# A change to a kernel

A Trainium2 kernel in Tile for eight cores. Each change is traced through the code before it is run; then its result is given, and at the end why.

## The inputs

From the reference program:

~~~python
kernel_name = 'mk_seq_postln_d1_jaxref_r8_4d3ddc'
~~~

The reference program's inputs, by name, type and shape, before any split over the cores:

~~~text
L0_attn_x: bfloat16 [16, 512, 128]
L0_attn_Wq: bfloat16 [128, 128]
L0_attn_Wk: bfloat16 [128, 128]
L0_attn_Wv: bfloat16 [128, 128]
L0_attn_Wo: bfloat16 [128, 128]
L0_attn_bo: bfloat16 [128]
L0_ffn_gamma: bfloat16 [128]
L0_ffn_beta: bfloat16 [128]
L0_ffn_Wg: bfloat16 [8, 128]
L0_ffn_W1: bfloat16 [8, 128, 512]
L0_ffn_b1: bfloat16 [8, 512]
L0_ffn_W2: bfloat16 [8, 512, 128]
L0_ffn_b2: bfloat16 [8, 128]
~~~

## The kernel

This version passes the check below.

~~~python
from contextlib import ExitStack
import ml_dtypes
import numpy as np
import concourse.bass as bass
import concourse.tile as tile
from concourse import mybir
from concourse.libnrt import (
    PhysicalAddress,
    get_dma_mask_from_physical,
    logical_to_physical_core_id,
)
BF = mybir.dt.bfloat16
F32 = mybir.dt.float32
ALU = mybir.AluOpType
ACT = mybir.ActivationFunctionType
AX = mybir.AxisListType
ET = mybir.EngineType
_N_CORES = 8
EPS = 1e-5
NB, S, D = 2, 512, 128
H, HD = 16, 8
E, F = 8, 512
def input_shard_spec():
    return {"L0_attn_x": (("core_a", "core_b", "hbm"), None, None)}
def _const_tables():
    p = np.arange(128)
    ident = np.eye(128, dtype=np.float32)
    maskv = (p[:, None] // 32 == np.arange(32)[None, :] // 8).astype(np.float32)
    tri = (np.arange(32)[None, :] >= p[:, None] % 32).astype(np.float32)
    maskk = np.repeat(((p[:, None] % 32) // 8 == np.arange(4)[None, :]), 32, axis=1).astype(np.float32)
    return np.concatenate([ident, maskk, maskv, tri], axis=1).astype(ml_dtypes.bfloat16)
UNITS = [[0]] + [[i, 16 - i] for i in range(1, 8)] + [[8]]
STEPS = [(kbs, pr) for kbs in UNITS for pr in range(2)]
SCALE = float(1.0 / np.sqrt(8.0))
def kernel(tc: tile.TileContext, ins: dict, outs: list) -> None:
    nc = tc.nc
    cbf_d = nc.inline_tensor(_const_tables(), name="cbf")
    with ExitStack() as ctx:
        _body(tc, nc, ctx, ins, outs[0], cbf_d)
def _body(tc, nc, ctx, ins, out, cbf_d):
    x = ins["L0_attn_x"]
    V, P, A, T = nc.vector, nc.gpsimd, nc.scalar, nc.tensor
    const = ctx.enter_context(tc.sbuf_pool(name="const", bufs=1))
    work = ctx.enter_context(tc.sbuf_pool(name="work", bufs=2))
    ptp = ctx.enter_context(tc.sbuf_pool(name="ptp", bufs=9))
    hp = ctx.enter_context(tc.sbuf_pool(name="hp", bufs=3))
    drp = ctx.enter_context(tc.tile_pool(name="drp", bufs=2, space=bass.MemoryType.DRAM))
    ps_m = ctx.enter_context(tc.psum_pool(name="ps_m", bufs=2))
    actx = ctx.enter_context(ExitStack())
    ps_sc = actx.enter_context(tc.psum_pool(name="ps_sc", bufs=2, reuse_waits="tile"))
    ps_nd = actx.enter_context(tc.psum_pool(name="ps_nd", bufs=1, reuse_waits="tile"))
    ctx.enter_context(tc.manual_schedule())
    x_sb = [const.tile([128, 4, D], BF, name=f"x_sb{b}") for b in range(NB)]
    cbf = const.tile([128, 320], BF, name="cbf_sb")
    wq = const.tile([128, 128], BF, name="wq")
    wk = const.tile([128, 128], BF, name="wk")
    wv = const.tile([128, 128], BF, name="wv")
    wo = const.tile([128, 128], BF, name="wo")
    nc.sync.dma_start(out=x_sb[0][:], in_=x[0].rearrange("(p t) d -> p t d", t=4))
    A.dma_start(out=cbf[:], in_=cbf_d[:])
    nc.sync.dma_start(out=wk[:], in_=ins["L0_attn_Wk"][:])
    A.dma_start(out=wq[:], in_=ins["L0_attn_Wq"][:])
    nc.sync.dma_start(out=wv[:], in_=ins["L0_attn_Wv"][:])
    nc.sync.dma_start(out=x_sb[1][:], in_=x[1].rearrange("(p t) d -> p t d", t=4))
    nc.sync.dma_start(out=wo[:], in_=ins["L0_attn_Wo"][:])
    ident = cbf[:, 0:128]
    maskk = cbf[:, 128:256].rearrange("p (j c) -> p j c", j=4)
    maskv = cbf[:, 256:288]
    tri = cbf[:, 288:320]
    dummy = const.tile([128, 512], BF, name="dummy")
    V.memset(dummy[:], 0.0)
    warm = const.tile([128, 1], F32, name="warm")
    V.memset(warm[:], 0.0)
    A.activation(warm[:], warm[:], ACT.Tanh)
    A.activation(warm[:], warm[:], ACT.Exp)
    nhalf = const.tile([128, 8], F32, name="nhalf")
    P.memset(nhalf[:], -0.5)
    bo_bc = const.tile([128, D], BF, name="bo_bc")
    P.dma_start(out=bo_bc[:], in_=ins["L0_attn_bo"][:].partition_broadcast(128))
    gam = const.tile([128, 1], BF, name="gam")
    bet = const.tile([128, 1], BF, name="bet")
    P.dma_start(out=gam[:], in_=ins["L0_ffn_gamma"][:].rearrange("(d o) -> d o", o=1))
    P.dma_start(out=bet[:], in_=ins["L0_ffn_beta"][:].rearrange("(d o) -> d o", o=1))
    wg = const.tile([8, 128], BF, name="wg")
    P.dma_start(out=wg[:], in_=ins["L0_ffn_Wg"][:])
    b1sb = const.tile([32, 128], BF, name="b1sb")
    P.dma_start(out=b1sb[:], in_=ins["L0_ffn_b1"].rearrange("e (c p) -> (e c) p", p=128))
    b2sb = const.tile([8, 128], BF, name="b2sb")
    P.dma_start(out=b2sb[:], in_=ins["L0_ffn_b2"][:])
    w1 = const.tile([128, E, F], BF, name="w1")
    w2 = const.tile([128, E, 4, D], BF, name="w2")
    for e in range(0, E, 2):
        nc.sync.dma_start(out=w1[:, e:e + 2, :], in_=ins["L0_ffn_W1"][e:e + 2].rearrange("e d f -> d e f"))
        nc.sync.dma_start(out=w2[:, e:e + 2], in_=ins["L0_ffn_W2"][e:e + 2].rearrange("e (c p) d -> p e c d", p=128))
    xb = [const.tile([128, 4, D], F32, name=f"xb{b}") for b in range(NB)]
    qt = [const.tile([128, S], BF, name=f"qt{b}") for b in range(NB)]
    xt = [const.tile([128, S], BF, name=f"xt{b}") for b in range(NB)]
    kbd = [const.tile([128, 16, 4, 32], BF, name=f"kbd{b}") for b in range(NB)]
    vbd = [const.tile([128, 16, 4, 32], BF, name=f"vbd{b}") for b in range(NB)]
    wgt = const.tile([128, 8], BF, name="wgt")
    b1t = const.tile([128, 32], F32, name="b1t")
    gt = [const.tile([128, 4, 8], F32, name=f"gt{b}") for b in range(NB)]
    x2 = [const.tile([128, 4, D], F32, name=f"x2{b}") for b in range(NB)]
    xnt = [const.tile([128, S], BF, name=f"xnt{b}") for b in range(NB)]
    acc = [const.tile([128, 4, D], F32, name=f"acc{b}") for b in range(NB)]
    attnT = [const.tile([128, 16, 32], BF, name=f"attnT{b}") for b in range(NB)]
    mine = [const.tile([128, 4, D], BF, name=f"mine{b}") for b in range(NB)]
    recv = [const.tile([128, _N_CORES, 4, D], BF, name=f"recv{b}") for b in range(NB)]
    def prep_small():
        t = ps_m.tile([128, 512], BF, name="misc")
        T.transpose(t[:, 0:8], wg[:], ident[0:8, 0:8])
        T.transpose(t[:, 8:40], b1sb[:], ident[0:32, 0:32])
        V.tensor_copy(out=wgt[:], in_=t[:, 0:8])
        V.tensor_copy(out=b1t[:], in_=t[:, 8:40])
    def prep_xt(b):
        t = ps_m.tile([128, 4, 128], BF, name="misc")
        for i in range(4):
            T.transpose(t[:, i], x_sb[b][:, i, :], ident)
        V.tensor_copy(out=xt[b][:].rearrange("d (p t) -> d t p", t=4), in_=t[:])
    kt = [const.tile([128, 16, 32], BF, name=f"kt{b}") for b in range(NB)]
    def evac(eng, o, i):
        if eng is A:
            A.copy(out=o, in_=i)
        else:
            eng.tensor_copy(out=o, in_=i)
    def prep_k(b, eng):
        t = ps_m.tile([128, 512], F32, name="misc")
        T.matmul(t[:], wk[:], xt[b][:], start=True, stop=True)
        evac(eng, kt[b][:].rearrange("p k c -> p (k c)"), t[:])
    def prep_kbd(b, k4, eng):
        eng.tensor_tensor(out=kbd[b][:, k4 * 4:k4 * 4 + 4], in0=kt[b][:, k4 * 4:k4 * 4 + 4].unsqueeze(2).to_broadcast([128, 4, 4, 32]),
                          in1=maskk.unsqueeze(1).to_broadcast([128, 4, 4, 32]), op=ALU.mult)
    def prep_q(b, eng):
        t = ps_m.tile([128, 512], F32, name="misc")
        T.matmul(t[:], wq[:], xt[b][:], start=True, stop=True)
        evac(eng, qt[b][:], t[:])
    def prep_v(b, k4):
        t = ps_m.tile([128, 512], F32, name="misc")
        for i in range(4):
            kb = k4 * 4 + i
            for j in range(4):
                T.matmul(t[32 * j:32 * j + 32, i * 128:(i + 1) * 128], xt[b][:, kb * 32:kb * 32 + 32], wv[:],
                         start=True, stop=True, skip_group_check=True)
        V.tensor_tensor(out=vbd[b][:, k4 * 4:k4 * 4 + 4].rearrange("p k g c -> p (k g) c"),
                        in0=t[:].rearrange("p (a c) -> p a c", c=32),
                        in1=maskv.unsqueeze(1).to_broadcast([128, 16, 32]), op=ALU.mult)
    sct, ptt, ndt = {}, {}, {}
    def wid(kbs):
        return sum(512 - 32 * kb for kb in kbs)
    def att_s(b, n):
        kbs, pr = STEPS[n]
        sc = ps_sc.tile([128, 2, 512], F32, name="sc")
        c0 = 0
        for kb in kbs:
            w = 512 - 32 * kb
            for gi in range(2):
                g = pr * 2 + gi
                T.matmul(sc[:, gi, c0:c0 + w], kbd[b][32 * g:32 * g + 32, kb].rearrange("p j c -> p (j c)"),
                         qt[b][32 * g:32 * g + 32, 32 * kb:512], start=True, stop=True)
            c0 += w
        pt = ptp.tile([128, 2, 512], BF, name="pt")
        A.activation(pt[:, :, 0:c0], sc[:, :, 0:c0], ACT.Exp, scale=SCALE)
        ptt[b, n] = pt
    def att_tri(b, n):
        kbs, pr = STEPS[n]
        pt = ptt[b, n]
        c0 = 0
        for kb in kbs:
            V.tensor_tensor(out=pt[:, :, c0:c0 + 32], in0=pt[:, :, c0:c0 + 32],
                            in1=tri.unsqueeze(1).to_broadcast([128, 2, 32]), op=ALU.mult)
            c0 += 512 - 32 * kb
    def att_pv(b, u):
        kbs = UNITS[u]
        pts = [ptt.pop((b, 2 * u + pr)) for pr in range(2)]
        if b not in ndt:
            ndt[b] = [ps_nd.tile([128, S], F32, name=f"nd{i}") for i in range(2)]
        if u and not (b == 0 and 3 <= u <= 6):
            for g in range(4):
                T.matmul(ndt[b][0][32 * g:32 * g + 32, 0:320], dummy[:, 0:32], dummy[:, 0:320], start=False, stop=False,
                         skip_group_check=True)
        c0 = 0
        for kb in kbs:
            w = 512 - 32 * kb
            for half in range(2):
                for g in range(4):
                    dn = half ^ (g // 2)
                    lhs = maskv if dn else vbd[b][:, kb, g, :]
                    T.matmul(ndt[b][dn][32 * g:32 * g + 32, 32 * kb:512], lhs, pts[g // 2][:, g % 2, c0:c0 + w],
                             start=kb == 0, stop=kb == 8, skip_group_check=True)
            c0 += w
    rect, att_t, scr = {}, {}, {}
    def att_norm(b):
        num, den = ndt[b]
        dt_ = work.tile([128, 16, 4, 8], F32, name="dent")
        rc = work.tile([128, 16, 4], F32, name="rc")
        rec = work.tile([128, S], F32, name="rec")
        at = work.tile([128, 16, 32], BF, name="at")
        scr[b] = drp.tile([128, S], BF, name="scr")
        V.transpose(dt_[:].rearrange("p k j d -> p (k j d)"), den[:])
        V.reciprocal(rc[:], dt_[:, :, :, 0])
        V.transpose(rec[:].rearrange("p (k j d) -> p k j d", j=4, d=8), rc[:].unsqueeze(3).to_broadcast([128, 16, 4, 8]))
        yield
        V.tensor_tensor(out=at[:].rearrange("p i q -> p q i"), in0=num[:].rearrange("p (q i) -> p q i", i=16),
                        in1=rec[:].rearrange("p (q i) -> p q i", i=16), op=ALU.mult)
        nc.sync.dma_start(out=scr[b][:], in_=at[:].rearrange("p i q -> p (i q)"))
        src = scr[b][:].rearrange("(h d) (q c) -> d q h c", d=8, c=32)
        for i in range(8):
            eng = P if i % 3 == 2 else nc.sync
            eng.dma_start(out=attnT[b][i::8], in_=src[i])
        yield
    xdone, accd = set(), set()
    def ffn_pre(b):
        pj = ps_m.tile([128, 4, D], F32, name="misc")
        av = attnT[b][:].rearrange("p h c -> p (h c)")
        for t in range(4):
            T.matmul(pj[:, t], av[:, t::4], wo[:], start=True, stop=True)
        z = work.tile([128, 4, D], F32, name="z")
        V.tensor_tensor(out=z[:], in0=pj[:], in1=xb[b][:], op=ALU.add)
        st = work.tile([128, 4, 6], F32, name="st")
        mv = work.tile([128, 4, 2], F32, name="mv")
        for i in range(4):
            V.bn_stats(st[:, i], z[:, i])
        yield
        for i in range(4):
            V.bn_aggr(mv[:, i], st[:, i])
        vv = work.tile([128, 2, 4], F32, name="vv")
        V.tensor_scalar(vv[:, 0], mv[:, :, 1], EPS, None, op0=ALU.add)
        V.tensor_scalar(vv[:, 1], mv[:, :, 1], 1.0 + EPS, EPS * EPS, op0=ALU.mult, op1=ALU.add)
        rr = work.tile([128, 2, 4], F32, name="rr")
        for k in (1, 0):
            P.tensor_tensor(out=rr[:, k], in0=vv[:, k], in1=nhalf[:, 0:4], op=ALU.pow)
        r1x2 = work.tile([128, 4], F32, name="r1x2")
        P.tensor_scalar(r1x2[:], rr[:, 0], 2.0, None, op0=ALU.mult)
        for i in range(4):
            P.tensor_scalar(x2[b][:, i], z[:, i], mv[:, i, 0:1], r1x2[:, i:i + 1], op0=ALU.subtract, op1=ALU.mult)
        yield
        yield
        xh = work.tile([128, 4, D], BF, name="xh")
        for i in range(4):
            V.tensor_scalar(xh[:, i], z[:, i], mv[:, i, 0:1], rr[:, 1, i:i + 1], op0=ALU.subtract, op1=ALU.mult)
        yield
        t = ps_m.tile([128, 512], BF, name="misc")
        for i in range(4):
            T.transpose(t[:, i * 128:(i + 1) * 128], xh[:, i, :], ident)
        V.tensor_scalar(xnt[b][:], t[:], gam[:], bet[:], op0=ALU.mult, op1=ALU.add)
        xdone.add(b)
        yield
        yield
        lg = ps_m.tile([128, 4, 8], F32, name="misc")
        for i in range(4):
            T.matmul(lg[:, i], xnt[b][:, i * 128:(i + 1) * 128], wgt[:], start=True, stop=True)
        lgs = work.tile([128, 4, 8], F32, name="lgs")
        V.tensor_copy(out=lgs[:], in_=lg[:])
        m8 = work.tile([128, 4, 8], F32, name="m8")
        for i in range(4):
            V.max(m8[:, i], lgs[:, i])
        ex = work.tile([128, 4, 8], F32, name="ex")
        V.tensor_tensor(out=ex[:], in0=lgs[:], in1=m8[:, :, 0:1].to_broadcast([128, 4, 8]), op=ALU.subtract)
        msk = work.tile([128, 4, 8], F32, name="msk")
        V.tensor_tensor(out=msk[:], in0=lgs[:], in1=m8[:, :, 1:2].to_broadcast([128, 4, 8]), op=ALU.is_ge)
        yield
        yield
        A.activation(ex[:], ex[:], ACT.Tanh, scale=0.5)
        yield
        V.tensor_scalar(ex[:], ex[:], -1.0, 1.0, op0=ALU.mult, op1=ALU.add)
        V.reciprocal(ex[:], ex[:])
        V.tensor_scalar(ex[:], ex[:], 2.0, -1.0, op0=ALU.mult, op1=ALU.add)
        zs = work.tile([128, 4], F32, name="zs")
        V.tensor_reduce(zs[:], ex[:], axis=AX.X, op=ALU.add)
        V.tensor_tensor(out=ex[:], in0=ex[:], in1=msk[:], op=ALU.mult)
        ts = work.tile([128, 4], F32, name="ts")
        V.tensor_reduce(ts[:], ex[:], axis=AX.X, op=ALU.add)
        V.scalar_tensor_tensor(ts[:], zs[:], 1e-9, ts[:], op0=ALU.mult, op1=ALU.add)
        V.reciprocal(ts[:], ts[:])
        V.tensor_tensor(out=gt[b][:], in0=ex[:], in1=ts[:].unsqueeze(2).to_broadcast([128, 4, 8]), op=ALU.mult)
        gtb = work.tile([128, 4, 8], BF, name="gtb")
        V.tensor_copy(out=gtb[:], in_=gt[b][:])
        yield
        yield
        t = ps_m.tile([128, 512], BF, name="misc")
        for i in range(4):
            T.transpose(t[0:8, i * 128:(i + 1) * 128], gtb[:, i, :], ident)
        gtt = work.tile([8, S], BF, name="gtt")
        V.tensor_copy(out=gtt[:], in_=t[0:8, :])
        yield
        yield
        t = ps_m.tile([128, 4, D], F32, name="misc")
        for i in range(4):
            T.matmul(t[:, i], gtt[:, i * 128:(i + 1) * 128], b2sb[:], start=True, stop=True)
        V.tensor_tensor(out=acc[b][:], in0=t[:], in1=x2[b][:], op=ALU.add)
        accd.add(b)
        yield
    htt = {}
    def moe_up(b, e, c):
        if c == 0:
            htt[b, e] = hp.tile([128, 4, S], BF, name="ht")
        ht = htt[b, e]
        hps = mpool[0].tile([128, 512], F32, name="hps")
        T.matmul(hps[:], w1[:, e, c * 128:(c + 1) * 128], xnt[b][:], start=True, stop=True)
        A.activation(ht[:, c], hps[:], ACT.Gelu_apprx_tanh, bias=b1t[:, e * 4 + c:e * 4 + c + 1])
    yt = {}
    def moe_down(b, e, i, late=False):
        ht = htt[b, e]
        if i == 0:
            yt[0] = mpool[1].tile([128, 4, D], F32, name="y")
        y = yt[0]
        for c in range(4):
            T.matmul(y[:, i], ht[:, c, i * 128:(i + 1) * 128], w2[:, e, c], start=c == 0, stop=c == 3)
        if late:
            combine(b, e, y, (i,))
        elif i == 3:
            pend.append((b, e, y, range(4)))
    pend = []
    def combine(b, e, y, ks):
        for k in ks:
            V.scalar_tensor_tensor(acc[b][:, k], y[:, k], gt[b][:, k, e:e + 1], acc[b][:, k], op0=ALU.mult, op1=ALU.add)
    def flush():
        while pend and pend[0][0] in accd:
            combine(*pend.pop(0))
    def warmup(n, cols):
        for _ in range(n):
            T.matmul(wps[0][:, 0:cols], dummy[:, 0:128], dummy[:, 0:cols], start=True, stop=True, skip_group_check=True)
    def final_ln(b, lo=0, hi=4):
        n = hi - lo
        st = work.tile([128, 4, 6], F32, name="stf")
        mv = work.tile([128, 4, 2], F32, name="mvf")
        for i in range(lo, hi):
            V.bn_stats(st[:, i], acc[b][:, i])
        yield
        for i in range(lo, hi):
            V.bn_aggr(mv[:, i], st[:, i])
        v3 = work.tile([128, 4], F32, name="v3")
        V.tensor_scalar(v3[:, 0:n], mv[:, lo:hi, 1], EPS, None, op0=ALU.add)
        r3 = work.tile([128, 4], F32, name="r3")
        P.tensor_tensor(out=r3[:, 0:n], in0=v3[:, 0:n], in1=nhalf[:, 0:n], op=ALU.pow)
        yield
        yield
        yield
        for i in range(lo, hi):
            V.tensor_scalar(mine[b][:, i], acc[b][:, i], mv[:, i, 0:1], r3[:, i - lo:i - lo + 1], op0=ALU.subtract, op1=ALU.mult)
        yield
    def send(cc, b):
        recv_sem = cc.sems[b]
        for arm in tc.SwitchCoreId(engines=[ET.Pool, ET.SP], n=128):
            rank = arm.logical % 8
            root = logical_to_physical_core_id(arm.logical - rank, arm.node_id_4)
            ra = PhysicalAddress.from_phys(root, node_id=arm.node_id_4)
            if rank != 0:
                mask = get_dma_mask_from_physical(arm.pa.phys, root)
                cc.remote_dma(recv[b][:, rank], mine[b][:], remote_sem=recv_sem, pid=ra.pnc,
                              routing_id=ra.rid, dma_engine_mask=mask)
            else:
                if b == 0:
                    cc.wait_entry_barrier(synchronizes=[recv[0][:], recv[1][:]])
                o = out.rearrange("(r b) (p t) d -> b p r (t d)", b=NB, t=4)[b]
                nc.sync.dma_start(out=o[:, 0], in_=mine[b][:].rearrange("p t d -> p (t d)"))
                total = 0
                for r in range(1, 8):
                    src = logical_to_physical_core_id(arm.logical + r, arm.node_id_4)
                    total += bin(get_dma_mask_from_physical(src, root)).count("1")
                cc.wait_inc(recv_sem, total, acquire=[recv[b][:]])
                nc.sync.dma_start(out=o[:, 1:8], in_=recv[b][:, 1:8].rearrange("p r t d -> p r (t d)"))
    mpool = []
    order = [0, 3, 1, 2]
    def prep1():
        prep_small()
        yield
        prep_xt(1)
        yield
        prep_k(1, V)
        yield
        prep_q(1, V)
        for k4 in order:
            prep_kbd(1, k4, P)
        yield
        for k4 in order:
            yield from until(lambda: cur[0][1] % 2 == 1)
            prep_v(1, k4)
            yield
    def until(f):
        while not f():
            yield
    cur = [None]
    ndt[0] = [ps_nd.tile([128, S], F32, name=f"nd{i}") for i in range(2)]
    wps = [ndt[0][0]]
    warmup(6, 512)
    prep_xt(0)
    warmup(1, 512)
    tk = ps_m.tile([128, 16, 32], F32, name="misc")
    tkf = tk[:].rearrange("p k c -> p (k c)")
    T.matmul(tkf, wk[:], xt[0][:], start=True, stop=True)
    V.tensor_tensor(out=kbd[0][:, 0:4], in0=tk[:, 0:4].unsqueeze(2).to_broadcast([128, 4, 4, 32]),
                    in1=maskk.unsqueeze(1).to_broadcast([128, 4, 4, 32]), op=ALU.mult)
    prep_q(0, A)
    A.copy(out=kt[0][:].rearrange("p k c -> p (k c)"), in_=tkf)
    warmup(2, 512)
    for k4 in order[1:]:
        prep_kbd(0, k4, P)
    for b in range(NB):
        P.tensor_tensor(out=xb[b][:], in0=x_sb[b][:], in1=bo_bc[:].unsqueeze(1).to_broadcast([128, 4, D]), op=ALU.add)
    jobs = []
    def tick():
        for q in list(jobs):
            while q:
                try:
                    next(q[0])
                    break
                except StopIteration:
                    q.pop(0)
            if not q:
                jobs.remove(q)
    def idle(n):
        for _ in range(n):
            yield
    seq = [(b, n) for b in range(NB) for n in range(18)]
    vat = {0: 0, 3: 3, 5: 1, 7: 2}
    for idx, (b, n) in enumerate(seq):
        att_s(b, n)
        if b == 0 and n in vat:
            prep_v(0, vat[n])
        cur[0] = (b, n)
        if (b, n) == (0, 6):
            jobs.append([prep1()])
        tick()
        if idx:
            att_tri(*seq[idx - 1])
        if n % 2 == 1 and idx > 1:
            pb, pn = seq[idx - 2]
            if (b, n) not in ((1, 3), (1, 5)):
                att_pv(pb, pn // 2)
        if (b, n) == (1, 1):
            jobs.append([att_norm(0), idle(8), ffn_pre(0)])
        if b == 1 and n in (5, 6):
            att_pv(1, n - 5)
    att_tri(*seq[-1])
    att_pv(1, 8)
    for _ in att_norm(1):
        pass
    while 0 not in xdone:
        tick()
    actx.close()
    mpool.append(ctx.enter_context(tc.psum_pool(name="ps_h", bufs=4, reuse_waits="tile")))
    mpool.append(ctx.enter_context(tc.psum_pool(name="ps_y", bufs=2, reuse_waits="tile")))
    ups = [(b, e, c) for b in range(NB) for e in range(E) for c in range(4)]
    for _ in range(6):
        moe_up(*ups.pop(0))
        tick()
    jobs.append([idle(6), ffn_pre(1)])
    def moe(k):
        b, e, i = k // 32, (k // 4) % 8, k % 4
        if ups:
            moe_up(*ups.pop(0))
        if i == 0:
            while len(pend) > 1:
                flush()
                if len(pend) > 1:
                    tick()
        moe_down(b, e, i, late=k >= 60)
        flush()
        if k == 34:
            jobs.append([final_ln(0)])
        tick()
        flush()
    for k in range(56):
        moe(k)
    with tc.collective(replica_groups=[list(range(8))], shared_outs=[recv[0][:], recv[1][:]], sems=2) as cc:
        send(cc, 0)
        for k in range(56, 64):
            moe(k)
        for _ in final_ln(1):
            pass
        send(cc, 1)
~~~

## The check

Each version is built for the chip and then run in the instruction-level simulator with its race detector on. The run must end, and the outputs must be finite and agree with the reference within bounds. A version can fail by a data race, a semaphore race, a deadlock, NaN or inf, wrong values, a read of memory that it has not written, or a refusal by the build. The simulator fills memory that was never written with NaN and refuses most reads of bytes that still belong to an earlier tile. Tile gives a tile its slot at its first write; tiles of one tag take their slots in the order in which the code first writes them, while other ready work may be reordered; a deadlock over slots is found when the kernel is built.

## Change 1, to the kernel above

~~~diff
--- before.py
+++ after.py
@@ -43,7 +43,7 @@
     const = ctx.enter_context(tc.sbuf_pool(name="const", bufs=1))
     work = ctx.enter_context(tc.sbuf_pool(name="work", bufs=2))
     ptp = ctx.enter_context(tc.sbuf_pool(name="ptp", bufs=9))
-    hp = ctx.enter_context(tc.sbuf_pool(name="hp", bufs=3))
+    hp = ctx.enter_context(tc.sbuf_pool(name="hp", bufs=5))
     drp = ctx.enter_context(tc.tile_pool(name="drp", bufs=2, space=bass.MemoryType.DRAM))
     ps_m = ctx.enter_context(tc.psum_pool(name="ps_m", bufs=2))
     actx = ctx.enter_context(ExitStack())
@@ -419,6 +419,8 @@
         if b == 0 and n in vat:
             prep_v(0, vat[n])
         cur[0] = (b, n)
+        if b == 0 and n in (1, 2):
+            warmup(2, 512)
         if (b, n) == (0, 6):
             jobs.append([prep1()])
         tick()
@@ -442,13 +444,13 @@
     mpool.append(ctx.enter_context(tc.psum_pool(name="ps_h", bufs=4, reuse_waits="tile")))
     mpool.append(ctx.enter_context(tc.psum_pool(name="ps_y", bufs=2, reuse_waits="tile")))
     ups = [(b, e, c) for b in range(NB) for e in range(E) for c in range(4)]
-    for _ in range(6):
+    for _ in range(13):
         moe_up(*ups.pop(0))
         tick()
     jobs.append([idle(6), ffn_pre(1)])
     def moe(k):
         b, e, i = k // 32, (k // 4) % 8, k % 4
-        if ups:
+        while ups and 64 - len(ups) - k < max(6, 13 - k // 5):
             moe_up(*ups.pop(0))
         if i == 0:
             while len(pend) > 1:
~~~

### Trace

1. The diff, in order.
 - `hp` goes from `bufs=3` to `bufs=5`: tag `ht`, `[128, 4, S]` BF, 4096 B per partition per slot.
 - `warmup(2, 512)` is added at (0,1) and (0,2): PE writes to `wps[0]`, which is `ndt[0][0]`, one PSUM bank, reading `dummy`.
 - The prologue issues 13 `moe_up` calls and ticks instead of 6: tags `ht` and `hps`, plus the job generators.
 - In `moe(k)`, one `moe_up` per call becomes a `while` with a lead of `max(6, 13 - k // 5)`.

2. SBUF space. Growth is 2 × 4096 = 8 KiB per partition. The large items are roughly 80 KiB in `const` (including `recv` 16 KiB, `w1` and `w2` 16 KiB, `kbd` and `vbd` 16 KiB), about 21 KiB in `work`, 18 KiB in `ptp` and now 20 KiB in `hp`. That is near 140 KiB against the roughly 208 KiB usable that the Trainium skill's SBUF page states. There is ample room.

3. Does the new warmup destroy part of the attention numerator? `wps = [ndt[0][0]]` is the accumulator that `att_pv` fills. The first `att_pv` needs `n % 2 == 1 and idx > 1`: idx 1 fails, idx 2 is even, and idx 3 calls `att_pv(0, 0)`. The warmups at idx 1 and 2 therefore precede every numerator matmul on PE. For u=0, kb=0, w=512 and `start=kb == 0` is true. On dn=0, half 0 covers g=0,1 and half 1 covers g=2,3, so all four quadrants and all 512 columns are restarted. The PSUM page says a `first_mm` matmul clears the bits of its bank and quadrants and overwrites; the TensorE page says matmuls start and complete in program order. The zeros vanish.

4. Could the added matmuls collide or read unwritten bytes? `dummy` is set by `V.memset(dummy[:], 0.0)` before the earlier warmups. Neighbouring `att_s` matmuls write `sc`, and `prep_v` writes `misc`, both different live tiles and hence different banks. Warmup and `att_pv` both contract over 128 partitions, so the row-tile exception on one bank does not arise. No engine reads `ndt[0]` until `att_norm(0)` at (1,1). Closed.

5. Prologue of 13: indices 0..12 touch `ht` tiles 0, 1, 2 and one chunk of tile 3. Four of five slots are used. With the old three slots, tile 3 would have waited on a `moe_down` issued later; five slots remove that. `hps` still has four banks, each freed by the preceding Gelu on ACT, so every reuse points backwards.

6. The 13 ticks drive `ffn_pre(0)`, which stands at the yield just after `xdone.add(b)`. Tick 2 issues `lg`, tick 4 Tanh, tick 5 `gt`, tick 7 `gtt`, tick 9 `acc` and `accd.add(0)`, tick 10 ends it. Tanh follows four Gelus on ACT; its input comes from matmuls issued earlier on PE. No cycle appears.

7. Loop lead, with U = ups issued. k=0: 13-0 < 13 is false, U=13. k=1: U=14. k=4: U=17. k=5: lead 12, 17-5=12, none. k=6: U=18. So U = k + lead. From k=35 the lead is 6, one less than the former k+7. Does a down run ahead of its ups? At i=0 it needs k+4 ups; 6 ≥ 4. k=56: U=62; k=58: U=64; k=60 needs 64. Closed.

8. Slot waits in the steady loop: the newest index is at most k+12, so its tile is at most k//4 + 3. Reuse of a slot needs tile k//4 - 2 or older, whose four downs were already issued. At k=4, index 16 opens tile 4, still a fresh slot. No forward wait exists.

9. Does a b=1 up read `xnt[1]` too early? Index 32 is issued when k + lead ≥ 33: k=23 gives 32, k=24 (lead 9) gives 33. Previously it was k=26. `[idle(6), ffn_pre(1)]` takes ticks 1–6 for idle, 7 for stats, 8 for `x2`, 9 blank, 10 for `xh`, 11 for `V.tensor_scalar(xnt[b][:], ...)`. With at least one tick per k, tick 11 falls by the end of k=10, so the write is recorded well before k=24. `acc[1]` comes at tick 20, by k=19, before b=1 results enter `pend` at k=35.

10. Tail: `final_ln(0)` at k=34 still follows the b=0, e=7 combine of k=31. Two ups (k=57, 58) now fall after `send(cc, 0)` inside the collective besides the one at k=56; they do not touch `recv` or `mine`.

11. No fault stands. The riskiest new access is the warmup into the numerator bank, closed by `start=kb == 0` over the full bank at idx 3; the next is the earlier read of `xnt[1]`, closed by the tick count. The forecast is a pass.

Verdict before the run: it passes the check (chance of passing: 95 in 100).

### Result

The version passed the check.

## Why change 1 passed

A near version read memory that it had not written, or went out of bounds:

~~~text
concourse.bass_interp.WorkerFailure: Worker process crashed during simulation: 1 (exit code 1), 2 (exit code 1), 3 (exit code 1), 4 (exit code 1), 5 (exit code 1), 6 (exit code 1), 7 (exit code 1), 8 (exit code 1)
Worker 1 raised RuntimeError: Attempt to read data for sbuf tensor ht_1649 (id: 143) accessed memory that's potentially conflicting with
- ht_1435 (line 296, id: 134)
(The other workers' errors are in this exception's `raised`, and on stderr.)
~~~

From that version to this one:

~~~diff
--- before.py
+++ after.py
@@ -451,5 +451,5 @@
     def moe(k):
         b, e, i = k // 32, (k // 4) % 8, k % 4
-        while ups and 64 - len(ups) - k < max(3, 13 - k // 5):
+        while ups and 64 - len(ups) - k < max(6, 13 - k // 5):
             moe_up(*ups.pop(0))
         if i == 0:
~~~

The change most easily breaks in the lead of `while ups and 64 - len(ups) - k < max(6, 13 - k // 5)`. At `i == 0`, `moe_down` reads `ht[:, c, i * 128:(i + 1) * 128]` for all four `c`, so when `k` is a multiple of 4, `k + 4` ups must already be issued. The loop leaves `k + lead`, capped at 64, and the floor of 6 keeps lead at 4 or more. At `k = 52`, 58 ups are issued and 56 are needed.

The near version's floor of 3 gives lead 4 at `k = 48` (52 issued, 52 needed) but lead 3 from `k = 50`. At `k = 52` it has 55. Index 55, `(1, 5, 3)`, is missing, so chunk 3 of the fourteenth `ht` tile is read before any Gelu writes it.

With `bufs=5` that tile reuses the slot of the ninth. The message says `ht_1649` is "potentially conflicting with" `ht_1435`; likely these are those two tiles, since the message gives no `k`.

The deciding rule, from the task's account of the simulator and from the message, is that most reads of bytes still owned by an earlier tile are refused, the one by this matmul among them. Program order in `moe` supplies the write here.

On a chip. No chip run of this version is shown, and a pass in the simulator leaves that open.

The trace in hindsight. The forecast was right. Step 7 decided it: "At i=0 it needs k+4 ups; 6 ≥ 4" is the very margin the near version loses. Step 8's slot distance recounts: newest tile `k//4 + 3`, five slots, so the displaced tile is `k//4 - 2` or older. The ticks of step 9 recount too (`xnt[1]` at 11, `acc[1]` at 20). Step 6 is late by one tick. `jobs.append([att_norm(0), idle(8), ffn_pre(0)])` at (1,1) comes after that step's `tick()`, so 16 ticks follow, at (1,2) to (1,17). `xdone.add(0)` falls at (1,16), the tick at (1,17) moves `ffn_pre(0)` to the second yield after it, and `while 0 not in xdone` never ticks. In the prologue `lg` therefore comes at tick 1, Tanh at tick 3 after three Gelus, `gt` at 4, `gtt` at 6, `acc[0]` at 8 and the end at 9. All of this still lies within the 13 ticks, so the step's conclusion stands. Step 4 places the first read of `ndt[0]` at (1,1), but `att_norm(0)` is only queued there and first runs at (1,2), which changes nothing. Step 10's three ups inside the collective, at `k` = 56, 57 and 58, are right; the kernel before had two, at 56 and 57. Step 11 did not rank the lead among the riskiest points. The pass settles the doubts about slot waits, at the build, and about the earlier `xnt[1]` read, in the simulator.

To carry over. When a producer's fixed lead in a software-pipelined loop becomes a shrinking one, compute its floor at each consumer's first read and compare it with the number of chunks that read takes, here 4.
